# A change to a kernel

A Trainium2 kernel in Tile. Each change is traced through the code before it is run; then its result is given, and at the end why.

## The kernel

This version passes the check below.

~~~python
from contextlib import ExitStack
import concourse.bass as bass
import concourse.tile as tile
from concourse import mybir
from concourse.masks import make_identity
from concourse._compat import with_exitstack
F32 = mybir.dt.float32
AF = mybir.ActivationFunctionType
ALU = mybir.AluOpType
AX = mybir.AxisListType
P = 128
B = 32
NB = P // B
EPS = 1e-5
NEG_BIG = 1e10
SLOPE = 0.2
TINY = 1e-37
G = 2
STEP = 22.4
DIRECT = 4
class Order:
    def __init__(self):
        self.todo = []
    def at(self, place, fn, *args):
        self.todo.append((place, len(self.todo), fn, args))
    def issue(self):
        for _, _, fn, args in sorted(self.todo, key=lambda t: t[:2]):
            fn(*args)
@with_exitstack
def gat_then_hypergraph_kernel(
    ctx: ExitStack,
    tc: tile.TileContext,
    x: bass.AP,
    adj: bass.AP,
    w0: bass.AP,
    b0: bass.AP,
    a_self: bass.AP,
    a_neigh: bass.AP,
    w1t: bass.AP,
    b1: bass.AP,
    gamma: bass.AP,
    beta: bass.AP,
    w2t: bass.AP,
    b2: bass.AP,
    out: bass.AP,
):
    nc = tc.nc
    N, C, F = x.shape
    H, _, U = w0.shape
    DH = w1t.shape[1]
    KF = F // P
    KH = DH // P
    HB = H // 2
    FB = HB * U
    QH = H // 4
    E = 2 * HB
    U1 = U + 1
    const = ctx.enter_context(tc.tile_pool(name="const", bufs=1))
    io = ctx.enter_context(tc.tile_pool(name="io", bufs=8))
    wk = ctx.enter_context(tc.tile_pool(name="wk", bufs=2))
    dr = ctx.enter_context(tc.tile_pool(name="dr", bufs=2, space=bass.MemoryType.DRAM))
    gp = ctx.enter_context(tc.tile_pool(name="gp", bufs=2))
    sm = ctx.enter_context(tc.tile_pool(name="sm", bufs=4))
    ps = ctx.enter_context(tc.tile_pool(name="ps", bufs=4, space=bass.MemoryType.PSUM))
    pa = ctx.enter_context(tc.tile_pool(name="pa", bufs=1, space=bass.MemoryType.PSUM))
    ctx.enter_context(tc.manual_schedule())
    def psum(name):
        return ps.tile([P, 512], F32, tag="ps", name=name)
    def psum4(name):
        return pa.tile([P, 4, 512], F32, tag="pa", name=name)
    ident = const.tile([P, P], F32, name="ident")
    make_identity(nc, ident)
    neghalf = const.tile([P, 1], F32, name="neghalf")
    nc.gpsimd.memset(neghalf, -0.5)
    S = [dict() for _ in range(N)]
    SP = [dict() for _ in range(N // G)]
    def load_x(n):
        S[n]["xt"] = io.tile([P, F], F32, tag="xt", name=f"xt_{n}")
        nc.sync.dma_start(S[n]["xt"], x[n])
    def load_adj(g):
        s = SP[g]
        s["at"] = gp.tile([P, G, P], F32, tag="at", name=f"at_{g}")
        nc.sync.dma_start(s["at"], adj[g * G : (g + 1) * G].rearrange("n c e -> c n e"))
        s["w"] = gp.tile([P, G, P], F32, tag="w", name=f"w_{g}")
        nc.sync.dma_start(s["w"], adj[g * G : (g + 1) * G, 0, :].partition_broadcast(P))
    load_x(0)
    ROWS = (a_self, a_neigh, b0, b1, b2)
    rows = const.tile([1, 4 * F + DH], F32, name="rows")
    gb = const.tile([2 * KH, P], F32, name="gb")
    at_row = 0
    row_of = []
    for v in ROWS:
        flat = v.rearrange("h u -> (h u)") if len(v.shape) == 2 else v
        width = flat.shape[0]
        nc.scalar.dma_start(rows[:, at_row : at_row + width], flat.unsqueeze(0))
        row_of.append(at_row)
        at_row += width
    load_adj(0)
    w0_sb = const.tile([P, KF, 2, FB + E], F32, name="w0_sb")
    w1_sb = const.tile([P, KF, DH], F32, name="w1_sb")
    w2_sb = const.tile([P, KH, F], F32, name="w2_sb")
    def load_w0(k):
        for b in range(2):
            nc.sync.dma_start(
                w0_sb[:, k, b, 0:FB].rearrange("p (h u) -> p h u", h=HB),
                w0[b * HB : (b + 1) * HB, k * P : (k + 1) * P, :].rearrange(
                    "h p u -> p h u"
                ),
            )
    def load_w1():
        nc.sync.dma_start(w1_sb, w1t.rearrange("(k p) h -> p k h", p=P))
    def load_w2():
        nc.sync.dma_start(gb[0:KH], gamma.rearrange("(k p) -> k p", p=P))
        nc.sync.dma_start(gb[KH : 2 * KH], beta.rearrange("(k p) -> k p", p=P))
        nc.sync.dma_start(w2_sb, w2t.rearrange("(k p) o -> p k o", p=P))
    ones = const.tile([1, P], F32, name="ones")
    nc.vector.memset(ones, 1.0)
    b0_bc = const.tile([P, F], F32, name="b0_bc")
    b1_bc = const.tile([P, DH], F32, name="b1_bc")
    b2_bc = const.tile([P, F], F32, name="b2_bc")
    bw_bc = const.tile([P, F], F32, name="bw_bc")
    gbT = const.tile([P, 2 * KH], F32, name="gbT")
    gmean = const.tile([P, KH], F32, name="gmean")
    a_bc = [psum(f"a_bc_{t}") for t in range(2)]
    an_bc = wk.tile([P, F], F32, tag="h1", name="an_bc")
    def spread(out, at):
        nc.tensor.matmul(out, ones, rows[:, at : at + F], start=True, stop=True)
    def score_rows():
        for t in range(2):
            spread(a_bc[t], row_of[t])
        nc.scalar.copy(an_bc, a_bc[1])
    def score_weights(k):
        for t in range(2):
            prod = wk.tile([P, 2, FB], F32, tag=("v", "zT")[t], name=f"prod_{t}_{k}")
            (nc.vector, nc.gpsimd)[t].tensor_tensor(
                prod,
                w0_sb[:, k, :, 0:FB],
                (a_bc[0], an_bc)[t].rearrange("p (b c) -> p b c", b=2),
                ALU.mult,
            )
            nc.vector.tensor_reduce(
                w0_sb[:, k, :, FB + t * HB : FB + (t + 1) * HB],
                prod.rearrange("p b (h u) -> p b h u", u=U),
                AX.X,
                ALU.add,
            )
    def bias_rows(i, out):
        for q in range(out.shape[1] // F):
            t = psum(f"bias_{i}_{q}")
            spread(t, row_of[i] + q * F)
            nc.scalar.copy(out[:, q * F : (q + 1) * F], t)
    def turn_gb():
        t = psum("gb_ps")
        nc.tensor.transpose(t[:, 0 : 2 * KH], gb, ident[0 : 2 * KH, 0 : 2 * KH])
        nc.vector.tensor_copy(gbT, t[:, 0 : 2 * KH])
        nc.vector.tensor_scalar(gmean, gbT[:, 0:KH], 1.0 / DH, None, ALU.mult)
    EW = P + QH
    pads = []
    for i in range(2):
        pad = const.tile([P, 2 * EW], F32, name=f"pad_{i}")
        nc.vector.memset(pad, 0.0)
        nc.vector.memset(
            pad[:, 0:P].rearrange("p (q y) -> p q y", y=32)[:, :, QH : 2 * QH], 1.0
        )
        nc.vector.memset(
            pad[:, P : 2 * P].rearrange("p (q y) -> p q y", y=32)[:, :, 0:QH], 1.0
        )
        pads.append(pad)
    dh = const.tile([P, QH], F32, name="dh")
    iq = ident.rearrange("p (q y) -> p q y", y=32)
    for j in range(QH):
        nc.vector.tensor_reduce(
            dh[:, j : j + 1], iq[:, :, j : 2 * QH : QH], AX.XY, ALU.add
        )
    diag = const.tile([P, QH, P], F32, name="diag")
    nc.vector.tensor_copy(diag, dh.unsqueeze(2).to_broadcast([P, QH, P]))
    NF = 3
    feats = []
    for i in range(NF):
        t = const.tile([P, H, U1], F32, name=f"feats_{i}")
        nc.gpsimd.memset(t[:, :, U : U + 1], 1.0)
        feats.append(t)
    sw = {}
    def second_rows(key):
        sw[key] = psum(f"{key}_ps")
        col = gbT[:, KH : 2 * KH] if key == "bw" else gmean
        for k in range(KH):
            nc.tensor.matmul(
                sw[key],
                col[:, k : k + 1].to_broadcast([P, P]),
                w2_sb[:, k],
                start=(k == 0),
                stop=(k == KH - 1),
            )
        if key == "bw":
            nc.scalar.copy(bw_bc, sw["bw"])
    def second_weights():
        for k in range(KH):
            nc.vector.scalar_tensor_tensor(
                w2_sb[:, k], w2_sb[:, k], gbT[:, k : k + 1], sw["cm"], ALU.mult, ALU.subtract
            )
    def norm_stats(n, key, pieces):
        st = sm.tile([P, len(pieces), 6], F32, tag="st", name=f"st_{key}{n}")
        for j, piece in enumerate(pieces):
            nc.vector.bn_stats(st[:, j, :], piece)
        S[n]["st" + key] = st
    def norm_rstd(n, key):
        mv = sm.tile([P, 2], F32, tag="mv", name=f"mv_{key}{n}")
        nc.vector.bn_aggr(mv, S[n].pop("st" + key))
        ve = sm.tile([P, 1], F32, tag="ve", name=f"ve_{key}{n}")
        nc.gpsimd.tensor_scalar(ve, mv[:, 1:2], EPS, None, ALU.add)
        rstd = sm.tile([P, 1], F32, tag="rstd" + key, name=f"rstd_{key}{n}")
        nc.gpsimd.tensor_tensor(rstd, ve, neghalf, ALU.pow)
        S[n]["mv" + key], S[n]["rstd" + key] = mv, rstd
    def norm_relu(n, key, out, xt):
        mv, rstd = S[n].pop("mv" + key), S[n].pop("rstd" + key)
        nmr = sm.tile([P, 1], F32, tag="nmr" + key, name=f"nmr_{key}{n}")
        nc.gpsimd.tensor_scalar(nmr, mv[:, 0:1], -1.0, rstd, ALU.mult, ALU.mult)
        nc.scalar.activation(out, xt, AF.Relu, bias=nmr, scale=rstd)
    def blocks(n, rows):
        if n < DIRECT:
            return rows.rearrange("p (k b y) -> p k b y", b=NB, y=B)
        return rows.rearrange("p (b k y) -> p k b y", b=NB, y=B)
    def send(n, key, rows, k):
        S[n][key + "r"] = rows
        if n < DIRECT:
            return
        d = dr.tile([P, NB, k * B], F32, tag=key + "d", name=f"{key}d_{n}")
        S[n][key + "d"] = d
        nc.sync.dma_start(d, rows.rearrange("p (b c) -> p b c", b=NB))
    def fetch(n, key, k):
        if n < DIRECT:
            return
        d = S[n].pop(key + "d")
        m = wk.tile(
            [P, NB, k * B], F32, tag=key + "m", name=f"{key}m_{n}", bufs=2
        )
        S[n][key + "m"] = m
        for b in range(NB):
            nc.sync.dma_start(
                m[b * B : (b + 1) * B], d[:, b, :].rearrange("(a x) r -> x a r", x=B)
            )
    def turn(n, key, k, tag, bufs=2):
        rows = S[n].pop(key + "r")
        S[n][tag] = wk.tile([P, k, P], F32, tag=tag, name=f"{tag}_{n}", bufs=bufs)
        if n < DIRECT:
            for q in range(k // 4):
                t = psum(f"{key}t_{n}_{q}")
                for j in range(4):
                    at = (q * 4 + j) * P
                    nc.tensor.transpose(t[:, j * P : (j + 1) * P], rows[:, at : at + P], ident)
                half = S[n][tag][:, q * 4 : (q + 1) * 4, :].rearrange("p k c -> p (k c)")
                if q:
                    nc.scalar.copy(half, t)
                else:
                    nc.vector.tensor_copy(half, t)
            return
        nc.vector.transpose(
            S[n][tag].rearrange("p k (a x) -> p k a x", x=B),
            S[n].pop(key + "m").rearrange("p a (k y) -> p k a y", y=B),
        )
    def adj_masks(g):
        s = SP[g]
        s["neg"] = gp.tile([P, G, P], F32, tag="neg", name=f"neg_{g}")
        nc.gpsimd.tensor_scalar(s["neg"], s["at"], 1.0, NEG_BIG, ALU.subtract, ALU.mult)
        s["hm"] = gp.tile([P, G, P], F32, tag="hm", name=f"hm_{g}")
        nc.vector.tensor_scalar(s["hm"], s["at"], 0.0, None, ALU.not_equal)
        hw = s.pop("w")
        nc.vector.tensor_tensor(hw, s["hm"], hw, ALU.mult)
        deg = sm.tile([P, G], F32, tag="deg", name=f"deg_{g}")
        nc.vector.tensor_reduce(deg, hw, AX.X, ALU.add)
        pos = sm.tile([P, G], F32, tag="pos", name=f"pos_{g}")
        nc.vector.tensor_scalar(pos, deg, 0.0, None, ALU.is_gt)
        nc.vector.tensor_scalar(deg, deg, TINY, None, ALU.max)
        nc.vector.reciprocal(deg, deg)
        s["dn"] = gp.tile([P, G], F32, tag="dn", name=f"dn_{g}", bufs=8)
        nc.vector.tensor_tensor(s["dn"], deg, pos, ALU.mult)
    def adj_turn(g):
        s = SP[g]
        s["a_ps"] = psum(f"a_{g}")
        hm = s.pop("hm")
        for i in range(G):
            nc.tensor.transpose(s["a_ps"][:, i * P : (i + 1) * P], hm[:, i, :], ident)
    def adj_weigh(g):
        s = SP[g]
        a_v = s.pop("a_ps")[:, : G * P].rearrange("p (g c) -> p g c", g=G)
        s["hmT"] = gp.tile([P, G, P], F32, tag="hmT", name=f"hmT_{g}")
        nc.scalar.copy(s["hmT"], a_v)
        be = sm.tile([P, G], F32, tag="be", name=f"be_{g}")
        nc.vector.tensor_reduce(be, s["hmT"], AX.X, ALU.add)
        nc.vector.tensor_scalar(be, be, 1.0, None, ALU.max)
        nc.vector.reciprocal(be, be)
        s["hmb"] = gp.tile([P, G, P], F32, tag="hmb", name=f"hmb_{g}")
        for i in range(G):
            nc.vector.tensor_scalar(
                s["hmb"][:, i, :], s["hmT"][:, i, :], be[:, i : i + 1], None, ALU.mult
            )
    def adj_square(g):
        s = SP[g]
        s["k_ps"] = psum(f"k_{g}")
        hmT, hmb = s.pop("hmT"), s.pop("hmb")
        for i in range(G):
            nc.tensor.matmul(
                s["k_ps"][:, i * P : (i + 1) * P],
                hmT[:, i, :],
                hmb[:, i, :],
                start=True,
                stop=True,
            )
    def adj_keep(g):
        s = SP[g]
        s["kk"] = gp.tile([P, G, P], F32, tag="kk", name=f"kk_{g}", bufs=6)
        nc.scalar.copy(
            s["kk"].rearrange("p g c -> p (g c)"), s.pop("k_ps")[:, : G * P]
        )
    def relu_x(n):
        s = S[n]
        s["xn"] = wk.tile([P, F], F32, tag="xn", name=f"xn_{n}")
        norm_relu(
            n,
            "a",
            blocks(n, s["xn"]),
            s["xt"].rearrange("p (k b y) -> p k b y", k=KF, y=B),
        )
    def features(n):
        s = S[n]
        s["f"] = psum4(f"f_{n}")
        hT = s.pop("hT")
        for k in range(KF):
            for b in range(2):
                nc.tensor.matmul(
                    s["f"][:, b, 0 : FB + E],
                    hT[:, k, :],
                    w0_sb[:, k, b, :],
                    start=(k == 0),
                    stop=(k == KF - 1),
                )
    def keep_features(n):
        s = S[n]
        f = s.pop("f")
        pad = pads[n % 2]
        for t in range(2):
            nc.vector.tensor_copy(
                pad[:, t * EW : t * EW + P]
                .rearrange("p (b q y) -> p b q y", b=2, y=32)[:, :, :, 0:QH],
                f[:, 0:2, FB + t * HB : FB + (t + 1) * HB].rearrange(
                    "p b (q j) -> p b q j", j=QH
                ),
            )
        nc.vector.tensor_tensor(
            feats[n % NF].rearrange("p (b h) u -> p b h u", b=2)[:, :, :, 0:U],
            f[:, 0:2, 0:FB].rearrange("p b (h u) -> p b h u", u=U),
            b0_bc.rearrange("p (b h u) -> p b h u", b=2, u=U),
            ALU.add,
        )
    def turn_e(n):
        s = S[n]
        s["eT"] = psum(f"eT_{n}")
        pad = pads[n % 2]
        for t in range(2):
            nc.tensor.transpose(
                s["eT"][:, t * P : (t + 1) * P], pad[:, t * P : (t + 1) * P], ident
            )
    def keep_e(n):
        s = S[n]
        eT = s.pop("eT")
        s["lt"] = wk.tile([P, P], F32, tag="lt", bufs=1, name=f"lt_{n}")
        nc.scalar.copy(s["lt"], eT[:, 0:P])
        s["rt"] = wk.tile([P, QH, P], F32, tag="rt", bufs=1, name=f"rt_{n}")
        nc.vector.tensor_tensor(
            s["rt"], diag, eT[:, P : 2 * P].unsqueeze(1).to_broadcast([P, QH, P]), ALU.mult
        )
    def scores(n):
        s = S[n]
        s["d"] = psum4(f"d_{n}")
        lt, rt = s.pop("lt"), s.pop("rt")
        for q in range(4):
            rows = slice(32 * q, 32 * q + 2 * QH)
            nc.tensor.matmul(
                s["d"][:, q, 0 : QH * P],
                lt[rows, :],
                rt[rows].rearrange("k h j -> k (h j)"),
                start=True,
                stop=True,
            )
    def leaky(n):
        s = S[n]
        d = s.pop("d")[:, :, 0 : QH * P]
        s["sc"] = wk.tile([P, H, P], F32, tag="sc", name=f"sc_{n}")
        part = s["sc"].rearrange("p (q h) j -> p q (h j)", q=4)
        nc.scalar.mul(part, d, SLOPE)
        s["dp"] = d, part
    def leaky_max(n):
        d, part = S[n].pop("dp")
        nc.vector.tensor_tensor(part, d, part, ALU.max)
    def mask(n):
        s = S[n]
        neg = SP[n // G]["neg"][:, n % G : n % G + 1, :]
        nc.gpsimd.tensor_tensor(s["sc"], s["sc"], neg.to_broadcast([P, H, P]), ALU.add)
    def row_max(n):
        s = S[n]
        s["nmx"] = sm.tile([P, H], F32, tag="nmx", name=f"nmx_{n}")
        nc.vector.tensor_reduce(s["nmx"], s["sc"], AX.X, ALU.max, negate=True)
    def exps(n):
        s = S[n]
        nmx, sc = s.pop("nmx"), s.pop("sc")
        s["pp"] = wk.tile([P, H * P], F32, tag="pp", name=f"pp_{n}")
        for h in range(H):
            nc.scalar.activation(
                blocks(n, s["pp"])[:, h],
                sc[:, h, :].rearrange("p (b y) -> p b y", y=B),
                AF.Exp,
                bias=nmx[:, h : h + 1],
            )
    def attend(n):
        s = S[n]
        s["av"] = psum4(f"av_{n}")
        pT = s.pop("pT")
        for h in range(H):
            b, j = divmod(h, HB)
            nc.tensor.matmul(
                s["av"][:, b, j * U1 : (j + 1) * U1],
                pT[:, h, :],
                feats[n % NF][:, h, :],
                start=True,
                stop=True,
            )
    def add_attention(n):
        s = S[n]
        av = s.pop("av")[:, 0:2, 0 : HB * U1].rearrange("p b (h u) -> p b h u", u=U1)
        rsum = sm.tile([P, 2, HB], F32, tag="rsum", name=f"rsum_{n}")
        nc.vector.reciprocal(rsum, av[:, :, :, U])
        o = wk.tile([P, 2, HB, U], F32, tag="o", name=f"o_{n}", bufs=1)
        for b in range(2):
            nc.vector.scalar_tensor_tensor(
                o[:, b],
                av[:, b, :, 0:U],
                0.0,
                rsum[:, b, :].unsqueeze(2).to_broadcast([P, HB, U]),
                ALU.max,
                ALU.mult,
            )
        nc.gpsimd.tensor_tensor(
            s["xt"], s["xt"], o.rearrange("p b h u -> p (b h u)"), ALU.add
        )
    def relu_h(n):
        s = S[n]
        s["h1"] = wk.tile([P, F], F32, tag="h1", name=f"h1_{n}")
        norm_relu(n, "b", s["h1"], s["xt"])
    def first_conv(n):
        s = S[n]
        s["z"] = psum(f"z_{n}")
        for k in range(KF):
            nc.tensor.matmul(
                s["z"][:, k * P : (k + 1) * P],
                s["h1"][:, k * P : (k + 1) * P],
                SP[n // G]["kk"][:, n % G, :],
                start=True,
                stop=True,
            )
    def keep_z(n):
        s = S[n]
        s["zT"] = wk.tile([P, KF, P], F32, tag="zT", name=f"zT_{n}")
        nc.scalar.copy(s["zT"].rearrange("p k c -> p (k c)"), s.pop("z"))
    def residual(n):
        s = S[n]
        nc.gpsimd.tensor_tensor(s["xt"], s["xt"], s["h1"], ALU.add)
        nc.gpsimd.tensor_tensor(s["xt"], s["xt"], b2_bc, ALU.add)
    def hidden(n, q, part):
        s = S[n]
        if part == 0:
            s[f"u{q}"] = psum(f"u_{n}_{q}")
        for k in range(part * KF // 2, (part + 1) * KF // 2):
            nc.tensor.matmul(
                s[f"u{q}"],
                s["zT"][:, k, :],
                w1_sb[:, k, q * 512 : (q + 1) * 512],
                start=(k == 0),
                stop=(k == KF - 1),
            )
    def keep_hidden(n, q):
        s = S[n]
        cols = slice(q * 512, (q + 1) * 512)
        if q == 0:
            s["r"] = wk.tile([P, DH], F32, tag="r", name=f"r_{n}")
        a = wk.tile([P, 512], F32, tag="a", name=f"a_{n}_{q}")
        nc.vector.scalar_tensor_tensor(
            a,
            s.pop(f"u{q}"),
            SP[n // G]["dn"][:, n % G : n % G + 1],
            b1_bc[:, cols],
            ALU.mult,
            ALU.add,
        )
        nc.scalar.activation(
            blocks(n, s["r"])[:, q * 4 : (q + 1) * 4],
            a.rearrange("p (k b y) -> p k b y", k=4, y=B),
            AF.Relu,
        )
    def outward(n, ks):
        s = S[n]
        if 0 in ks:
            s["vp"] = psum(f"v_{n}")
        for k in ks:
            nc.tensor.matmul(
                s["vp"],
                s["rT"][:, k, :],
                w2_sb[:, k, :],
                start=(k == 0),
                stop=(k == KH - 1),
            )
    def keep_v(n):
        s = S[n]
        s["v"] = wk.tile([P, F], F32, tag="v", name=f"v_{n}")
        s.pop("mvc")
        nc.vector.scalar_tensor_tensor(
            s["v"], s.pop("vp"), s.pop("rstdc"), bw_bc, ALU.mult, ALU.add
        )
    def second_conv(n):
        s = S[n]
        s["y"] = psum(f"y_{n}")
        nc.tensor.matmul(
            s["y"], SP[n // G]["kk"][:, n % G, :], s.pop("v"), start=True, stop=True
        )
    def finish(n):
        s = S[n]
        nc.vector.scalar_tensor_tensor(
            s["xt"],
            s.pop("y"),
            SP[n // G]["dn"][:, n % G : n % G + 1],
            s["xt"],
            ALU.mult,
            ALU.add,
        )
        nc.sync.dma_start(out[n], s.pop("xt"))
    order = Order()
    order.at(-30, score_rows)
    for k in range(KF):
        order.at(-40 + k, load_w0, k)
        order.at(-12 + k, score_weights, k)
    order.at(-12, bias_rows, 2, b0_bc)
    order.at(45, turn_gb)
    order.at(2, load_w1)
    order.at(9.5, bias_rows, 3, b1_bc)
    order.at(9.6, bias_rows, 4, b2_bc)
    order.at(24, load_w2)
    order.at(50.1, second_rows, "bw")
    order.at(58.1, second_rows, "cm")
    order.at(59, second_weights)
    for n in range(N):
        t = n * STEP
        if n % G == 0:
            g = n // G
            if g:
                order.at(t - 41, load_adj, g)
            order.at(t - 19.2, adj_masks, g)
            order.at(t - 10.8, adj_turn, g)
            order.at(t - 3.5, adj_weigh, g)
            order.at(t + 11.6, adj_square, g)
            order.at(t + 12.1, adj_keep, g)
        if n > 0:
            order.at(t - 34, load_x, n)
        order.at(t - 22, lambda n: norm_stats(n, "a", [S[n]["xt"]]), n)
        order.at(t - 21.5, norm_rstd, n, "a")
        order.at(t - 15.3, relu_x, n)
        order.at(t - 14.3, lambda n: send(n, "x", S[n].pop("xn"), KF), n)
        order.at(t - 11.3, lambda n: fetch(n, "x", KF), n)
        order.at(t - 4.6, lambda n: turn(n, "x", KF, "hT"), n)
        order.at(t, features, n)
        order.at(t + 3.6, keep_features, n)
        order.at(t + 6.2, turn_e, n)
        order.at(t + 6.5, keep_e, n)
        order.at(t + 8.2, scores, n)
        order.at(t + 8.9, leaky, n)
        order.at(t + 10.0, leaky_max, n)
        order.at(t + 11.3, mask, n)
        order.at(t + 13.7, row_max, n)
        order.at(t + 15.0, exps, n)
        order.at(t + 17.7, lambda n: send(n, "p", S[n].pop("pp"), H), n)
        order.at(t + 20.6, lambda n: fetch(n, "p", H), n)
        t += STEP
        order.at(t + 8.4, lambda n: turn(n, "p", H, "pT"), n)
        order.at(t + 15, attend, n)
        order.at(t + 16.7, add_attention, n)
        order.at(t + 19.4, lambda n: norm_stats(n, "b", [S[n]["xt"]]), n)
        order.at(t + 20.2, norm_rstd, n, "b")
        order.at(t + 21.3, relu_h, n)
        t += STEP
        order.at(t - 0.2, residual, n)
        order.at(t + 3.6, first_conv, n)
        order.at(t + 4.5, keep_z, n)
        order.at(t + 6.4, hidden, n, 0, 0)
        order.at(t + 8.8, hidden, n, 0, 1)
        order.at(t + 10.5, keep_hidden, n, 0)
        order.at(t + 12.0, hidden, n, 1, 0)
        order.at(t + 13.5, hidden, n, 1, 1)
        order.at(t + 15.2, keep_hidden, n, 1)
        order.at(t + 18.4, lambda n: send(n, "r", S[n]["r"], KH), n)
        order.at(
            t + 17.1,
            lambda n: norm_stats(
                n,
                "c",
                [S[n]["r"][:, q * 512 : (q + 1) * 512] for q in range(2)],
            ),
            n,
        )
        order.at(t + 18, norm_rstd, n, "c")
        order.at(t + 21.5, lambda n: fetch(n, "r", KH), n)
        t += STEP
        order.at(t + 12.6, lambda n: turn(n, "r", KH, "rT", 3), n)
        order.at(t + 17, outward, n, range(6))
        t += STEP
        order.at(t + 4.4, outward, n, range(6, KH))
        order.at(t + 7.2, keep_v, n)
        order.at(t + 11.0, second_conv, n)
        order.at(t + 12.0, finish, n)
    order.issue()
def kernel(**inputs):
    import numpy as np
    import concourse.bacc as bacc
    from concourse.bass_utils import run_bass_kernel_spmd
    nc = bacc.Bacc("TRN2", target_bir_lowering=False, num_devices=1)
    given = [
        ("x", inputs["x"]),
        ("adj", inputs["adj"]),
        ("w0", inputs["L0_gnn_W"]),
        ("b0", inputs["L0_gnn_b"]),
        ("a_self", inputs["L0_gnn_a_self"]),
        ("a_neigh", inputs["L0_gnn_a_neigh"]),
        ("w1t", np.asarray(inputs["L1_gnn_W1"]).T),
        ("b1", inputs["L1_gnn_b1"]),
        ("gamma", inputs["L1_gnn_gamma"]),
        ("beta", inputs["L1_gnn_beta"]),
        ("w2t", np.asarray(inputs["L1_gnn_W2"]).T),
        ("b2", inputs["L1_gnn_b2"]),
    ]
    arrays, args = {}, []
    for name, a in given:
        a = np.ascontiguousarray(a)
        arrays[f"in_{name}"] = a
        args.append(
            nc.dram_tensor(
                f"in_{name}", a.shape, mybir.dt.from_np(a.dtype), kind="ExternalInput"
            ).ap()
        )
    out = nc.dram_tensor("out_0", arrays["in_x"].shape, F32, kind="ExternalOutput").ap()
    with tile.TileContext(nc) as tc:
        gat_then_hypergraph_kernel(tc, *args, out)
    r = run_bass_kernel_spmd(nc, [arrays], core_ids=[0])
    return r.results[0]["out_0"]
~~~

## The check

Each version is built for the chip and then run in the instruction-level simulator with its race detector on. The run must end, and the outputs must be finite and agree with the reference within bounds. A version can fail by a data race, a semaphore race, a deadlock, NaN or inf, wrong values, a read of memory that it has not written, or a refusal by the build. The simulator fills memory that was never written with NaN and refuses most reads of bytes that still belong to an earlier tile. Tile gives a tile its slot at its first write; tiles of one tag take their slots in the order in which the code first writes them, while other ready work may be reordered; a deadlock over slots is found when the kernel is built.

## Change 1, to the kernel above

~~~diff
--- before.py
+++ after.py
@@ -16,7 +16,7 @@
 SLOPE = 0.2
 TINY = 1e-37
 G = 2
-STEP = 22.4
+STEP = 21.3
 DIRECT = 4
 class Order:
     def __init__(self):
@@ -53,15 +53,18 @@
     HB = H // 2
     FB = HB * U
     QH = H // 4
+    KP = KH // 2
+    FV = F // 2
     E = 2 * HB
     U1 = U + 1
     const = ctx.enter_context(tc.tile_pool(name="const", bufs=1))
-    io = ctx.enter_context(tc.tile_pool(name="io", bufs=8))
+    io = ctx.enter_context(tc.tile_pool(name="io", bufs=10))
     wk = ctx.enter_context(tc.tile_pool(name="wk", bufs=2))
     dr = ctx.enter_context(tc.tile_pool(name="dr", bufs=2, space=bass.MemoryType.DRAM))
     gp = ctx.enter_context(tc.tile_pool(name="gp", bufs=2))
     sm = ctx.enter_context(tc.tile_pool(name="sm", bufs=4))
-    ps = ctx.enter_context(tc.tile_pool(name="ps", bufs=4, space=bass.MemoryType.PSUM))
+    ps = ctx.enter_context(tc.tile_pool(name="ps", bufs=2, space=bass.MemoryType.PSUM))
+    pv = ctx.enter_context(tc.tile_pool(name="pv", bufs=1, space=bass.MemoryType.PSUM))
     pa = ctx.enter_context(tc.tile_pool(name="pa", bufs=1, space=bass.MemoryType.PSUM))
     ctx.enter_context(tc.manual_schedule())
     def psum(name):
@@ -84,17 +87,20 @@
         s["w"] = gp.tile([P, G, P], F32, tag="w", name=f"w_{g}")
         nc.sync.dma_start(s["w"], adj[g * G : (g + 1) * G, 0, :].partition_broadcast(P))
     load_x(0)
-    ROWS = (a_self, a_neigh, b0, b1, b2)
-    rows = const.tile([1, 4 * F + DH], F32, name="rows")
+    t1, t2, t4 = (const.tile([P, KP, FV], F32, name=f"w2_t{i}") for i in (1, 2, 4))
     gb = const.tile([2 * KH, P], F32, name="gb")
-    at_row = 0
-    row_of = []
-    for v in ROWS:
+    rows = {}
+    for key, v, tile_, at in (
+        ("a_self", a_self, t1, 0),
+        ("a_neigh", a_neigh, t1, F),
+        ("b0", b0, t2, 0),
+        ("b2", b2, t2, F),
+        ("b1", b1, t4, 0),
+    ):
         flat = v.rearrange("h u -> (h u)") if len(v.shape) == 2 else v
-        width = flat.shape[0]
-        nc.scalar.dma_start(rows[:, at_row : at_row + width], flat.unsqueeze(0))
-        row_of.append(at_row)
-        at_row += width
+        row = tile_[0:1].rearrange("o k c -> o (k c)")
+        rows[key] = row[:, at : at + flat.shape[0]]
+        nc.scalar.dma_start(rows[key], flat.unsqueeze(0))
     load_adj(0)
     w0_sb = const.tile([P, KF, 2, FB + E], F32, name="w0_sb")
     w1_sb = const.tile([P, KF, DH], F32, name="w1_sb")
@@ -121,17 +127,18 @@
     bw_bc = const.tile([P, F], F32, name="bw_bc")
     gbT = const.tile([P, 2 * KH], F32, name="gbT")
     gmean = const.tile([P, KH], F32, name="gmean")
-    a_bc = [psum(f"a_bc_{t}") for t in range(2)]
+    a_ps = psum4("a_bc")
+    a_bc = [a_ps[:, t] for t in range(2)]
     an_bc = wk.tile([P, F], F32, tag="h1", name="an_bc")
-    def spread(out, at):
-        nc.tensor.matmul(out, ones, rows[:, at : at + F], start=True, stop=True)
+    def spread(out, row):
+        nc.tensor.matmul(out, ones, row, start=True, stop=True)
     def score_rows():
-        for t in range(2):
-            spread(a_bc[t], row_of[t])
+        spread(a_bc[0], rows["a_self"])
+        spread(a_bc[1], rows["a_neigh"])
         nc.scalar.copy(an_bc, a_bc[1])
     def score_weights(k):
         for t in range(2):
-            prod = wk.tile([P, 2, FB], F32, tag=("v", "zT")[t], name=f"prod_{t}_{k}")
+            prod = wk.tile([P, 2, FB], F32, tag=("xn", "zT")[t], name=f"prod_{t}_{k}")
             (nc.vector, nc.gpsimd)[t].tensor_tensor(
                 prod,
                 w0_sb[:, k, :, 0:FB],
@@ -144,10 +151,10 @@
                 AX.X,
                 ALU.add,
             )
-    def bias_rows(i, out):
+    def bias_rows(key, out):
         for q in range(out.shape[1] // F):
-            t = psum(f"bias_{i}_{q}")
-            spread(t, row_of[i] + q * F)
+            t = psum(f"{key}_{q}")
+            spread(t, rows[key][:, q * F : (q + 1) * F])
             nc.scalar.copy(out[:, q * F : (q + 1) * F], t)
     def turn_gb():
         t = psum("gb_ps")
@@ -199,6 +206,16 @@
             nc.vector.scalar_tensor_tensor(
                 w2_sb[:, k], w2_sb[:, k], gbT[:, k : k + 1], sw["cm"], ALU.mult, ALU.subtract
             )
+    W2 = {
+        (i, j): w2_sb[:, i * KP : (i + 1) * KP, j * FV : (j + 1) * FV]
+        for i in range(2)
+        for j in range(2)
+    }
+    def block_weights():
+        nc.gpsimd.tensor_tensor(t1, W2[0, 1], W2[0, 0], ALU.subtract)
+        nc.gpsimd.tensor_tensor(t2, W2[1, 1], t1, ALU.subtract)
+        nc.gpsimd.tensor_tensor(W2[0, 1], W2[1, 1], W2[0, 1], ALU.subtract)
+        nc.gpsimd.tensor_tensor(t4, W2[1, 0], t2, ALU.subtract)
     def norm_stats(n, key, pieces):
         st = sm.tile([P, len(pieces), 6], F32, tag="st", name=f"st_{key}{n}")
         for j, piece in enumerate(pieces):
@@ -233,7 +250,7 @@
             return
         d = S[n].pop(key + "d")
         m = wk.tile(
-            [P, NB, k * B], F32, tag=key + "m", name=f"{key}m_{n}", bufs=2
+            [P, NB, k * B], F32, tag=key + "m", name=f"{key}m_{n}", bufs=1 + (key == "x")
         )
         S[n][key + "m"] = m
         for b in range(NB):
@@ -404,7 +421,7 @@
     def exps(n):
         s = S[n]
         nmx, sc = s.pop("nmx"), s.pop("sc")
-        s["pp"] = wk.tile([P, H * P], F32, tag="pp", name=f"pp_{n}")
+        s["pp"] = wk.tile([P, H * P], F32, tag="pp", name=f"pp_{n}", bufs=1)
         for h in range(H):
             nc.scalar.activation(
                 blocks(n, s["pp"])[:, h],
@@ -497,25 +514,75 @@
             a.rearrange("p (k b y) -> p k b y", k=4, y=B),
             AF.Relu,
         )
-    def outward(n, ks):
-        s = S[n]
-        if 0 in ks:
-            s["vp"] = psum(f"v_{n}")
-        for k in ks:
+    def sums(g, i):
+        a, b, p = S[g * G], S[g * G + 1], SP[g]
+        p[f"s{i}"] = wk.tile([P, KP, P], F32, tag=f"s{i}", name=f"s{i}_{g}", bufs=1)
+        a0, a1 = a["rT"][:, 0:KP], a["rT"][:, KP:KH]
+        b0, b1 = b["rT"][:, 0:KP], b["rT"][:, KP:KH]
+        x, y, op = {
+            1: (b0, b1, ALU.add),
+            2: (p.get("s1"), a0, ALU.subtract),
+            3: (a0, b0, ALU.subtract),
+            4: (a1, p.get("s2"), ALU.subtract),
+        }[i]
+        nc.gpsimd.tensor_tensor(p[f"s{i}"], x, y, op)
+    def product(g, i):
+        a, b, p = S[g * G], S[g * G + 1], SP[g]
+        left, right, bank = {
+            1: (a["rT"][:, 0:KP], W2[0, 0], "x"),
+            2: (a["rT"][:, KP:KH], W2[1, 0], "x"),
+            3: (p.get("s4"), W2[1, 1], "z"),
+            4: (b["rT"][:, KP:KH], t4, "y"),
+            5: (p.get("s1"), t1, "z"),
+            6: (p.get("s2"), t2, "y"),
+            7: (p.get("s3"), W2[0, 1], "y"),
+        }[i]
+        first = i in (1, 5, 6)
+        if first:
+            tag = "vy" if bank == "y" else "vx"
+            p[bank] = pv.tile([P, 512], F32, tag=tag, name=f"v{bank}_{g}")
+        for k in range(KP):
             nc.tensor.matmul(
-                s["vp"],
-                s["rT"][:, k, :],
-                w2_sb[:, k, :],
-                start=(k == 0),
-                stop=(k == KH - 1),
-            )
-    def keep_v(n):
-        s = S[n]
-        s["v"] = wk.tile([P, F], F32, tag="v", name=f"v_{n}")
-        s.pop("mvc")
+                p[bank][:, 0:FV],
+                left[:, k, :],
+                right[:, k, :],
+                start=(first and k == 0),
+                stop=(k == KP - 1),
+                skip_group_check=not first,
+            )
+    def temp(g, key):
+        SP[g][key] = wk.tile([P, FV], F32, tag=key, name=f"{key}_{g}", bufs=1)
+        return SP[g][key]
+    def keep_p1(g):
+        p = SP[g]
+        for i in range(G):
+            n = g * G + i
+            S[n].pop("mvc")
+            one = temp(g, f"one{i}")
+            nc.scalar.activation(one, p["x"][:, 0:FV], AF.Copy, scale=S[n]["rstdc"])
+        for key, i, j in (("a1", 0, 1), ("b1", 1, 1), ("b0", 1, 0)):
+            nc.gpsimd.tensor_tensor(
+                temp(g, key), p[f"one{i}"], bw_bc[:, j * FV : (j + 1) * FV], ALU.add
+            )
+    def meet(g, i, bank, out, other):
         nc.vector.scalar_tensor_tensor(
-            s["v"], s.pop("vp"), s.pop("rstdc"), bw_bc, ALU.mult, ALU.add
-        )
+            out, SP[g][bank][:, 0:FV], S[g * G + i]["rstdc"], other, ALU.mult, ALU.add
+        )
+    def new_v(n):
+        S[n]["v"] = wk.tile([P, F], F32, tag="v", name=f"v_{n}")
+    def keep_p2(g):
+        new_v(g * G)
+        meet(g, 0, "x", S[g * G]["v"][:, 0:FV], bw_bc[:, 0:FV])
+    def keep_p6(g):
+        meet(g, 0, "y", temp(g, "u2"), SP[g]["a1"])
+    def keep_p7(g):
+        meet(g, 1, "y", temp(g, "u3"), SP[g]["b1"])
+        new_v(g * G + 1)
+        meet(g, 1, "z", S[g * G + 1]["v"][:, FV:F], SP[g]["u3"])
+    def keep_p3(g):
+        meet(g, 0, "z", S[g * G]["v"][:, FV:F], SP[g]["u2"])
+    def keep_p4(g):
+        meet(g, 1, "y", S[g * G + 1]["v"][:, 0:FV], SP[g]["b0"])
     def second_conv(n):
         s = S[n]
         s["y"] = psum(f"y_{n}")
@@ -533,71 +600,73 @@
             ALU.add,
         )
         nc.sync.dma_start(out[n], s.pop("xt"))
+    KEEP = {1: keep_p1, 2: keep_p2, 3: keep_p3, 4: keep_p4, 6: keep_p6, 7: keep_p7}
     order = Order()
     order.at(-30, score_rows)
     for k in range(KF):
         order.at(-40 + k, load_w0, k)
         order.at(-12 + k, score_weights, k)
-    order.at(-12, bias_rows, 2, b0_bc)
+    order.at(-12, bias_rows, "b0", b0_bc)
     order.at(45, turn_gb)
     order.at(2, load_w1)
-    order.at(9.5, bias_rows, 3, b1_bc)
-    order.at(9.6, bias_rows, 4, b2_bc)
+    order.at(9.5, bias_rows, "b1", b1_bc)
+    order.at(9.6, bias_rows, "b2", b2_bc)
     order.at(24, load_w2)
     order.at(50.1, second_rows, "bw")
     order.at(58.1, second_rows, "cm")
     order.at(59, second_weights)
+    order.at(60, block_weights)
     for n in range(N):
         t = n * STEP
         if n % G == 0:
             g = n // G
             if g:
-                order.at(t - 41, load_adj, g)
-            order.at(t - 19.2, adj_masks, g)
-            order.at(t - 10.8, adj_turn, g)
-            order.at(t - 3.5, adj_weigh, g)
-            order.at(t + 11.6, adj_square, g)
-            order.at(t + 12.1, adj_keep, g)
+                order.at(t - 38, load_adj, g)
+            order.at(t - STEP + 5.8, adj_masks, g)
+            order.at(t - STEP + 8.0, adj_turn, g)
+            order.at(t - 2.5, adj_weigh, g)
+            order.at(t + 8.0, adj_square, g)
+            order.at(t + 8.5, adj_keep, g)
         if n > 0:
-            order.at(t - 34, load_x, n)
-        order.at(t - 22, lambda n: norm_stats(n, "a", [S[n]["xt"]]), n)
-        order.at(t - 21.5, norm_rstd, n, "a")
-        order.at(t - 15.3, relu_x, n)
-        order.at(t - 14.3, lambda n: send(n, "x", S[n].pop("xn"), KF), n)
-        order.at(t - 11.3, lambda n: fetch(n, "x", KF), n)
-        order.at(t - 4.6, lambda n: turn(n, "x", KF, "hT"), n)
+            order.at(t - 32, load_x, n)
+        order.at(t - 20, lambda n: norm_stats(n, "a", [S[n]["xt"]]), n)
+        order.at(t - 19.5, norm_rstd, n, "a")
+        order.at(t - 16.5, relu_x, n)
+        order.at(t - 15.5, lambda n: send(n, "x", S[n].pop("xn"), KF), n)
+        order.at(t - 12.5, lambda n: fetch(n, "x", KF), n)
+        order.at(t - 5.0, lambda n: turn(n, "x", KF, "hT"), n)
         order.at(t, features, n)
         order.at(t + 3.6, keep_features, n)
-        order.at(t + 6.2, turn_e, n)
-        order.at(t + 6.5, keep_e, n)
-        order.at(t + 8.2, scores, n)
-        order.at(t + 8.9, leaky, n)
-        order.at(t + 10.0, leaky_max, n)
-        order.at(t + 11.3, mask, n)
-        order.at(t + 13.7, row_max, n)
-        order.at(t + 15.0, exps, n)
-        order.at(t + 17.7, lambda n: send(n, "p", S[n].pop("pp"), H), n)
-        order.at(t + 20.6, lambda n: fetch(n, "p", H), n)
+        order.at(t + 4.45, turn_e, n)
+        order.at(t + 5.4, keep_e, n)
+        order.at(t + 7.3, scores, n)
+        order.at(t + 8.0, leaky, n)
+        order.at(t + 9.2, leaky_max, n)
+        order.at(t + 10.5, mask, n)
+        order.at(t + 13.0, row_max, n)
+        order.at(t + 14.3, exps, n)
+        order.at(t + 17.0, lambda n: send(n, "p", S[n].pop("pp"), H), n)
+        order.at(t + 20.0, lambda n: fetch(n, "p", H), n)
         t += STEP
-        order.at(t + 8.4, lambda n: turn(n, "p", H, "pT"), n)
-        order.at(t + 15, attend, n)
-        order.at(t + 16.7, add_attention, n)
-        order.at(t + 19.4, lambda n: norm_stats(n, "b", [S[n]["xt"]]), n)
-        order.at(t + 20.2, norm_rstd, n, "b")
-        order.at(t + 21.3, relu_h, n)
+        order.at(t + (4.4 if n < DIRECT else 7.8), lambda n: turn(n, "p", H, "pT"), n)
+        order.at(t + 17.0, attend, n)
+        order.at(t + 18.8, add_attention, n)
         t += STEP
-        order.at(t - 0.2, residual, n)
-        order.at(t + 3.6, first_conv, n)
-        order.at(t + 4.5, keep_z, n)
-        order.at(t + 6.4, hidden, n, 0, 0)
-        order.at(t + 8.8, hidden, n, 0, 1)
-        order.at(t + 10.5, keep_hidden, n, 0)
-        order.at(t + 12.0, hidden, n, 1, 0)
+        order.at(t - 0.2, lambda n: norm_stats(n, "b", [S[n]["xt"]]), n)
+        order.at(t + 0.7, norm_rstd, n, "b")
+        order.at(t + 2.0, relu_h, n)
+        order.at(t + 2.3, residual, n)
+        order.at(t + 6.4, first_conv, n)
+        order.at(t + 7.3, keep_z, n)
+        order.at(t + 9.9, hidden, n, 0, 0)
+        order.at(t + 10.0, hidden, n, 0, 1)
+        order.at(t + 13.8, keep_hidden, n, 0)
+        order.at(t + 13.4, hidden, n, 1, 0)
         order.at(t + 13.5, hidden, n, 1, 1)
-        order.at(t + 15.2, keep_hidden, n, 1)
-        order.at(t + 18.4, lambda n: send(n, "r", S[n]["r"], KH), n)
+        order.at(t + 17.1, keep_hidden, n, 1)
+        order.at(t + 18.7, lambda n: send(n, "r", S[n]["r"], KH), n)
         order.at(
-            t + 17.1,
+            t + 19.9,
             lambda n: norm_stats(
                 n,
                 "c",
@@ -605,16 +674,33 @@
             ),
             n,
         )
-        order.at(t + 18, norm_rstd, n, "c")
-        order.at(t + 21.5, lambda n: fetch(n, "r", KH), n)
         t += STEP
-        order.at(t + 12.6, lambda n: turn(n, "r", KH, "rT", 3), n)
-        order.at(t + 17, outward, n, range(6))
-        t += STEP
-        order.at(t + 4.4, outward, n, range(6, KH))
-        order.at(t + 7.2, keep_v, n)
-        order.at(t + 11.0, second_conv, n)
-        order.at(t + 12.0, finish, n)
+        order.at(t + 1.5, norm_rstd, n, "c")
+        order.at(t + 0.6, lambda n: fetch(n, "r", KH), n)
+        order.at(
+            t + (8.2 if n < DIRECT else 11.4), lambda n: turn(n, "r", KH, "rT", 3), n
+        )
+        if n % G == G - 1:
+            g = n // G
+            t += STEP
+            for i, place in ((1, 4.8), (2, 4.9), (3, 7), (4, 7.1)):
+                order.at(t + place, sums, g, i)
+            for i, place, keep in (
+                (1, 4.7, 6.5),
+                (2, 18.7, 20.3),
+                (6, 20.4, STEP + 0.8),
+                (5, STEP + 4.7, None),
+                (7, STEP + 8.3, STEP + 10.5),
+                (3, STEP + 18.7, STEP + 20.3),
+                (4, STEP + 20.4, STEP * 2 + 0.8),
+            ):
+                order.at(t + place, product, g, i)
+                if keep:
+                    order.at(t + keep, KEEP[i], g)
+            for i in range(G):
+                m = t + (2 + i) * STEP
+                order.at(m + 3.58, second_conv, g * G + i)
+                order.at(m + 4.6, finish, g * G + i)
     order.issue()
 def kernel(**inputs):
     import numpy as np
~~~

### Trace

1. The diff, hunk by hunk.
   - STEP goes from 22.4 to 21.3. KP and FV are new, and io goes from 8 to 10 slots.
   - `ps` goes from 4 banks to 2, and a new pool `pv` has tags `vx` and `vy`, one bank each.
   - `rows` is replaced by row 0 of the new const tiles `t1`, `t2`, `t4`.
   - `a_bc` moves into the `pa` tile, and `prod` moves from tag `v` to tag `xn`.
   - `block_weights` forms differences of `w2_sb` blocks on GpSimd.
   - `pm`, `rm` and `pp` drop to one slot.
   - `outward`/`keep_v` become `sums`, `product` and seven keeps over a pair of graphs, with tags `s1`..`s4`, `one0`, `one1`, `a1`, `b1`, `b0`, `u2`, `u3`.
   - The places are rewritten.

2. Shapes. F=512 and DH=1024 follow from the 512-column pieces, so KF=4, KH=8, KP=4, FV=256. H is not printed. H=8, U=64, QH=2 fits the one-bank and rearrange uses and is assumed for the space sum. Row 0 of a `[P, 4, 256]` tile holds 1024 floats: `a_self` and `a_neigh` fill `t1`, `b0` and `b2` fill `t2`, `b1` fills `t4`. Each `spread` reads 512 columns on one partition, matching `ones`.

3. Are the rows overwritten early? Their last read is `bias_rows("b2")` at 9.6, while `block_weights` is at 60. These are ordinary tile accesses, so the write-after-read dependency is tracked. This closes.

4. Algebra. With A=[[a0,a1],[b0,b1]]:
   - s1=b0+b1, s2=s1−a0, s3=a0−b0, s4=a1−s2.
   - t1=W01−W00, t2=W11−t1, W01 becomes W11−W01, t4=W10−t2 (the usual T4 negated).
   - Bank x: P1, then P1+P2. Bank y: P6, +P7, +P4. Bank z: P5, +P3.
   - v of the first graph is x·rstd+bw, and P5+P3 joined to `u2`=P6+P1+bw. The second gets P5+`u3`, with `u3`=P6+P7+P1+bw, and P6+P7+P4+`b0`.
   
   All four are the Winograd outputs, and the minus sign of P4 is absorbed by t4. The per-row rstd is the right graph's in each `meet`. `W2[0,1]` is overwritten after its use in t1, and only product 7 reads it later.

5. Do the written bits survive? `start=(first and k == 0)` fires for products 1, 5 and 6 only. The Trainium skill's PSUM page says a matmul without the first flag adds where the bit is set, that engine reads do not alter the bits, and that a synchronised mid-group read is allowed. Each `pv` tile owns a whole bank, so no other group clears it.

6. Bank turns, with T=(2g+5)·STEP. x is last read by `keep_p2` at T+20.3, and z opens at T+STEP+4.7 in the same `vx`. z is last read at T+STEP+20.3, and the next x opens at T+2·STEP+4.7. y runs from T+20.4 to T+2·STEP+0.8, and the next y opens at T+2·STEP+20.4. Banks: 2+2+4=8. This fits exactly.

7. SBUF sum in bytes per partition. const: 74,816 (t tiles 12,288; w0 8,448; w1 and w2 16,384 each; broadcasts 10,240; feats 6,240; pads 2,112; the rest small). io: 20,480. wk: 96,768 (rT 12,288; pT, sc, r 8,192 each; s tags 8,192; temps 7,168; the others 44,544). gp: 18,688. sm: 1,792. Total 212,544, against about 212,800. It fits with a few hundred bytes left, a thin margin.

8. Single-slot and long-lived tags.
   - `pm`: fetch at 20.0, turn at 7.8 of the next step.
   - `rm`: 0.6 to 11.4.
   - `pp`: 14.3 until the send at 17.0, or 4.4 of the next step when direct.
   - rT with 3 slots: b' is written at step 2g+6, 11.4, after a's last read by product 2 at step 2g+5, 18.7. a'' is written at step 2g+7, after product 4 at step 2g+6, 20.4.
   - `rstdc` with 4 slots: the fourth next is written at step 2g+7, 1.5, after `keep_p3` at step 2g+6, 20.3.
   - `v` with 2 slots: the next a is written at T+2·STEP+20.3, after `second_conv` at T+2·STEP+3.58.
   - xt: nine steps plus a little, under 10 slots.
   - `prod` shares `xn` with `xn_0`, live from -16.5 to -5; the second slot serves the four products.

9. Two `ps` slots. Steady state: y [3.58, 4.6], eT [4.45, 5.4], z [6.4, 7.3], k [8.0, 8.5] on even steps, a_ps [8.0, 18.8] on odd steps, u0 [9.9, 13.8], u1 [13.4, 17.1]. At 13.4 on an odd step a third tile is wanted. It needs u0's release by `keep_hidden(n, 0)`, which needs only finished matmuls and is on VectorE, so TensorE waits and proceeds.

10. Step 2 is worse. u1 of graph 0 is live from 56.0 to 59.7 and `cm` from 58.1 to 59. `turn(3, "x")` is direct and asks for a third bank at 63.9−5.0=58.9. Its `nc.vector.tensor_copy(half, t)` precedes `second_weights` (59) and `keep_hidden` (59.7) on VectorE in code order, and those two readers free the slots. With VectorE held strictly to code order this is a cycle. With ready work allowed past the blocked copy, `second_weights` depends on neither the copy nor the turn, and frees the bank. `manual_schedule` is not printed; the stated rule lets other ready work be reordered, so the cycle is not established.

11. Early direct cases. Turn p at 4.4 belongs to steps 1 to 4, before any y exists (step 7). Turn r at 8.2 needs one slot beside a_ps or k, freed by its own copy. These close.

12. Operands. GpSimd touches SBUF only in `sums`, `block_weights` and `keep_p1`. The PSUM reads are on ScalarE with a `[P,1]` scale, and on VectorE with one PSUM tensor. These are legal.

13. Weighing. The riskiest point is the third `ps` tile at 58.9, closed by `second_weights` being ready independently of it if work may be reordered. Next is the space margin of a few hundred bytes. Values and bank turns check out. The forecast is a pass, with a slot deadlock at build as the main alternative.

Verdict before the run: it passes the check (chance of passing: 64 in 100).

### Result

The version deadlocked.

~~~text
DeadlockException: Deadlock detected!
Tile xt_3_0_550 (needed by I-551, InstMatmult from kernel.py::268) is waiting for a slot of tag 'ps' of pool 'ps' (bufs=2); all of that tag's slots are held by cm_ps_540, u_0_1_522.
If the tiles on a line above must be live at the same time, raise bufs= for their tag or give some of them another tag.
  line 734, in kernel: with tile.TileContext(nc) as tc:
~~~

## Trying a fix

Step 10 found this cycle: `xt_3_0` is the tile that `turn(3, "x")` claims at 58.9, while `cm` waits for `second_weights` at 59 and `u_0_1` for `keep_hidden` at 59.7. Both readers stood behind the blocked copy on VectorE. Moving the `cm` reader to 58.2 frees a slot first. `hidden(n, 1, ...)` also claims before its release at 13.8, so it moves too.

~~~diff
--- before.py
+++ after.py
@@ -615,5 +615,5 @@
     order.at(50.1, second_rows, "bw")
     order.at(58.1, second_rows, "cm")
-    order.at(59, second_weights)
+    order.at(58.2, second_weights)
     order.at(60, block_weights)
     for n in range(N):
@@ -662,6 +662,6 @@
         order.at(t + 10.0, hidden, n, 0, 1)
         order.at(t + 13.8, keep_hidden, n, 0)
-        order.at(t + 13.4, hidden, n, 1, 0)
-        order.at(t + 13.5, hidden, n, 1, 1)
+        order.at(t + 13.85, hidden, n, 1, 0)
+        order.at(t + 13.9, hidden, n, 1, 1)
         order.at(t + 17.1, keep_hidden, n, 1)
         order.at(t + 18.7, lambda n: send(n, "r", S[n]["r"], KH), n)
~~~

At 58.1 only `u_0_1` is open, so `cm` takes the other slot and gives it back at 58.2, before `turn(3, "x")` at 58.9. On odd steps `a_ps` and one `u` tile are then the most held at once. A recount of all `ps` tiles finds no third claim before a release in code order. TensorE keeps its own instruction order. What remains is the space total with a few hundred bytes to spare, and any value fault that the deadlock hid. Chance of passing: 85 in 100.

The patched version passed the check.

The patched version passed the check; it was not run on a chip. The first hunk cures the fault: `cm` is read and released before `turn(3, "x")` claims its slot. It gives up no part of change 1. The run did not test the second hunk alone, so it does not show that `hidden(n, 1, ...)` at 13.4 was a fault. TensorE's own instruction order is unchanged by that hunk.

## Why change 1 failed

Two tiles may fill a two-slot tag only if some reader that frees one can run before the third claim is met; a reader queued on its engine behind an instruction that needs the claimed tile cannot. This follows from VectorE keeping code order, likely set by `tc.manual_schedule()`. Before the change, `turn(3, "x")` came at 67.2−4.6=62.6, after both readers (59 and 44.8+15.2=60.0), and `ps` had four slots.

On a chip. The build stops while the instructions are being ordered, so no program exists and nothing reaches a chip.

The trace in hindsight. Step 10 found the exact cycle, then let `second_weights` pass the blocked copy because other ready work may be reordered. That was assumed, not shown, for a kernel that calls `ctx.enter_context(tc.manual_schedule())`. The name, and the hand-set place of every instruction, pointed to a kept order.

Step 9 closed another third tile: `a_ps` [8.0, 18.8], u0 and u1 at 13.4 in odd steps, first at 77.3. There `keep_hidden(n, 0)` is not queued behind u1's own reader, so the closure is plausible, but the build stopped earlier. The patched version does not test it either, since it claims u1 at 13.85, after that reader at 13.8.

Two counts in the trace were wrong without bearing on the result. Step 1 speaks of seven keeps, but `KEEP` has six, since product 5 has none. Step 8 gives `xt` nine steps plus a little, but for n > 0 it lives from n·STEP−32 to (n+7)·STEP+4.6, which is 185.7, or about 8.7 steps.

To carry over. When a change cuts a tag's slots or moves the places of its claims or readers in a kernel under `tc.manual_schedule()`, list every place where more tiles than slots are live, one-off setup tiles included. Treat it as a deadlock if each releasing reader stands, on its own engine, behind an instruction that needs the waiting tile, directly or through other instructions.
